# Self-attention start-up reworked: input load in parts, transposes streamed per tile, first key projection reordered, PSUM banks of early fills reassigned

A Trainium2 kernel in raw Bass, reviewed for correctness before it was run.

## The reference

~~~python
import numpy as np
import jax
import jax.numpy as jnp
def _softmax(x, axis=-1):
    return jax.nn.softmax(x, axis=axis)
def _gelu(x):
    return jax.nn.gelu(x, approximate=True)
def _silu(x):
    return jax.nn.silu(x)
def _sigmoid(x):
    return jax.nn.sigmoid(x)
def _layernorm(x, axis=-1, eps=1e-05):
    m = jnp.mean(x, axis=axis, keepdims=True)
    v = jnp.var(x, axis=axis, keepdims=True)
    return (x - m) / jnp.sqrt(v + eps)
def _scatter_add(tgt, idx, src, axis=0):
    return tgt.at[idx].add(src)
def _segment_sum(src, seg, n):
    return jax.ops.segment_sum(src, seg, n)
kernel_name = 'mk_decoder_preln_d1_seqx_r8_92bb44'
def setup_inputs(seed: int=0):
    np.random.seed(seed)
    _w = jnp.asarray
    def _rec_inputs():
        import jax
        import jax.numpy as jnp
        _rk = jax.random.key(seed)
        x = -0.0003929 + 0.9999 * jax.random.normal(jax.random.fold_in(_rk, 1), (8, 256, 256), jnp.float32)
        _lenS = 256 - jax.random.randint(jax.random.fold_in(_rk, 7), (8,), 0, max(1, 256 // 4) + 1, jnp.int32)
        _lenS2 = 64 - jax.random.randint(jax.random.fold_in(_rk, 8), (8,), 0, max(1, 64 // 4) + 1, jnp.int32)
        _ctx_1024P = jax.random.normal(jax.random.fold_in(_rk, 11), (8, 16, 128), jnp.float32)
        _ctx_1024c = jax.random.dirichlet(jax.random.fold_in(_rk, 511), 0.3 * jnp.ones((16,), jnp.float32), (8, 64))
        _ctx_1024t = jnp.einsum('bsk,bkd->bsd', _ctx_1024c, _ctx_1024P)
        _ctx_1024t = _ctx_1024t * jax.lax.rsqrt(jnp.mean(jnp.square(_ctx_1024t)) + 1e-12) * 0.953939
        ctx_1024 = -0.000494167 + 1.00018 * (_ctx_1024t + 0.3 * jax.random.normal(jax.random.fold_in(_rk, 611), (8, 64, 128), jnp.float32))
        _validS = jnp.arange(256)[None, :] < _lenS[:, None]
        _validS2 = jnp.arange(64)[None, :] < _lenS2[:, None]
        _causal = jnp.tril(jnp.ones((256, 256), dtype=bool))
        mask_BxS2_bf1 = jnp.ones((8, 64), dtype=bool)
        return (x, ctx_1024, mask_BxS2_bf1)
    x, ctx_1024, mask_BxS2_bf1 = _rec_inputs()
    def _L0_attn_setup():
        import jax, jax.numpy as jnp
        import numpy as np
        B, S, HID = (1, 512, 256)
        NH, NKV, D = (16, 4, 128)
        QPG = NH // NKV
        GROUP = (QPG + 2) * D
        TOTAL = NKV * GROUP
        key = jax.random.key(seed)
        k0, k1, k2 = jax.random.split(key, 3)
        x = jax.random.normal(k0, (B, S, HID), dtype=jnp.float32)
        weight_qkv = jax.random.normal(k1, (TOTAL, HID), dtype=jnp.float32) * 0.02
        weight_proj = jax.random.normal(k2, (HID, NH * D), dtype=jnp.float32) * 0.02
        return {'x': x, 'weight_qkv': weight_qkv, 'weight_proj': weight_proj}
    _L0_attn_all = _L0_attn_setup()
    _L0_attn_in = {k: v for k, v in _L0_attn_all.items() if k in ('weight_qkv', 'weight_proj')}
    del _L0_attn_all
    def _L0_xattn_setup():
        import jax, jax.numpy as jnp
        import numpy as np
        N_HEADS = 16
        N_KV_HEADS = 8
        HEAD_DIM = 128
        D_TEXT = 256
        D_VISION = 128
        GROUPS = N_HEADS // N_KV_HEADS
        key = jax.random.key(seed)
        ks = jax.random.split(key, 6)
        B, T_text, T_vis = (4, 256, 72)
        text_hidden = jax.random.normal(ks[0], (B, T_text, D_TEXT), dtype=jnp.float32)
        vision_tokens = jax.random.normal(ks[1], (B, T_vis, D_VISION), dtype=jnp.float32)
        vision_mask = jnp.ones((B, T_vis), dtype=bool)
        s = 0.02
        Wq = jax.random.normal(ks[2], (D_TEXT, N_HEADS * HEAD_DIM), dtype=jnp.float32) * s
        Wk = jax.random.normal(ks[3], (D_VISION, N_KV_HEADS * HEAD_DIM), dtype=jnp.float32) * s
        Wv = jax.random.normal(ks[4], (D_VISION, N_KV_HEADS * HEAD_DIM), dtype=jnp.float32) * s
        Wo = jax.random.normal(ks[5], (N_HEADS * HEAD_DIM, D_TEXT), dtype=jnp.float32) * s
        return {'text_hidden': text_hidden, 'vision_tokens': vision_tokens, 'vision_mask': vision_mask, 'Wq': Wq, 'Wk': Wk, 'Wv': Wv, 'Wo': Wo}
    _L0_xattn_all = _L0_xattn_setup()
    _L0_xattn_in = {k: v for k, v in _L0_xattn_all.items() if k in ('Wq', 'Wk', 'Wv', 'Wo')}
    del _L0_xattn_all
    def _L0_ffn_setup():
        import jax, jax.numpy as jnp
        import numpy as np
        NUM_EXPERTS = 8
        TOP_K = 2
        EMB = 256
        MLP = 512
        B, S = (4, 128)
        key = jax.random.key(seed)
        ks = jax.random.split(key, 5)
        scale_x = 1.0
        return {'x': jax.random.normal(ks[0], (B, S, EMB), dtype=jnp.float32), 'gate_kernel': jax.random.normal(ks[1], (EMB, NUM_EXPERTS), dtype=jnp.float32) / np.sqrt(EMB), 'w0_kernel': jax.random.normal(ks[2], (NUM_EXPERTS, EMB, MLP), dtype=jnp.float32) / np.sqrt(EMB), 'w1_kernel': jax.random.normal(ks[3], (NUM_EXPERTS, EMB, MLP), dtype=jnp.float32) / np.sqrt(EMB), 'wo_kernel': jax.random.normal(ks[4], (NUM_EXPERTS, MLP, EMB), dtype=jnp.float32) / np.sqrt(MLP)}
    _L0_ffn_all = _L0_ffn_setup()
    _L0_ffn_in = {k: v for k, v in _L0_ffn_all.items() if k in ('gate_kernel', 'w0_kernel', 'w1_kernel', 'wo_kernel')}
    del _L0_ffn_all
    return {'x': x, 'ctx_1024': ctx_1024, 'mask_BxS2_bf1': mask_BxS2_bf1, 'L0_attn_weight_qkv': _L0_attn_in['weight_qkv'], 'L0_attn_weight_proj': _L0_attn_in['weight_proj'], 'L0_xattn_Wq': _L0_xattn_in['Wq'], 'L0_xattn_Wk': _L0_xattn_in['Wk'], 'L0_xattn_Wv': _L0_xattn_in['Wv'], 'L0_xattn_Wo': _L0_xattn_in['Wo'], 'L0_ffn_gate_kernel': _L0_ffn_in['gate_kernel'], 'L0_ffn_w0_kernel': _L0_ffn_in['w0_kernel'], 'L0_ffn_w1_kernel': _L0_ffn_in['w1_kernel'], 'L0_ffn_wo_kernel': _L0_ffn_in['wo_kernel']}
def reference(x, ctx_1024, mask_BxS2_bf1, L0_attn_weight_qkv, L0_attn_weight_proj, L0_xattn_Wq, L0_xattn_Wk, L0_xattn_Wv, L0_xattn_Wo, L0_ffn_gate_kernel, L0_ffn_w0_kernel, L0_ffn_w1_kernel, L0_ffn_wo_kernel):
    import jax
    import jax.numpy as jnp
    def _L0_attn_ref(x, weight_qkv, weight_proj):
        import jax, jax.numpy as jnp
        import numpy as np
        B, S, HID = (1, 512, 256)
        NH, NKV, D = (16, 4, 128)
        QPG = NH // NKV
        GROUP = (QPG + 2) * D
        TOTAL = NKV * GROUP
        b, s, _ = x.shape
        qkv = jnp.einsum('bsh,ph->bsp', x, weight_qkv).reshape(b, s, NKV, GROUP)
        q = qkv[..., :QPG * D].reshape(b, s, NKV, QPG, D)
        k = qkv[..., QPG * D:(QPG + 1) * D]
        v = qkv[..., (QPG + 1) * D:]
        scale = 1.0 / jnp.sqrt(jnp.float32(D))
        scores = jnp.einsum('bsgqd,btgd->bgqst', q, k) * scale
        causal = jnp.tril(jnp.ones((s, s), dtype=bool))
        scores = jnp.where(causal, scores, jnp.finfo(scores.dtype).min)
        attn = jax.nn.softmax(scores, axis=-1)
        out = jnp.einsum('bgqst,btgd->bsgqd', attn, v)
        out = out.reshape(b, s, NH * D)
        return jnp.einsum('bse,he->bsh', out, weight_proj)
    def _L0_xattn_ref(text_hidden, vision_tokens, vision_mask, Wq, Wk, Wv, Wo):
        import jax, jax.numpy as jnp
        import numpy as np
        N_HEADS = 16
        N_KV_HEADS = 8
        HEAD_DIM = 128
        D_TEXT = 256
        D_VISION = 128
        GROUPS = N_HEADS // N_KV_HEADS
        B, T_text, _ = text_hidden.shape
        T_vis = vision_tokens.shape[1]
        scale = jnp.float32(np.sqrt(HEAD_DIM))
        q = (text_hidden @ Wq).reshape(B, T_text, N_HEADS, HEAD_DIM).transpose(0, 2, 1, 3)
        k = (vision_tokens @ Wk).reshape(B, T_vis, N_KV_HEADS, HEAD_DIM).transpose(0, 2, 1, 3)
        v = (vision_tokens @ Wv).reshape(B, T_vis, N_KV_HEADS, HEAD_DIM).transpose(0, 2, 1, 3)
        k = jnp.repeat(k, GROUPS, axis=1)
        v = jnp.repeat(v, GROUPS, axis=1)
        scores = jnp.einsum('bhtd,bhsd->bhts', q, k) / scale
        mask = vision_mask[:, None, None, :]
        scores = jnp.where(mask, scores, -jnp.inf)
        attn = jax.nn.softmax(scores, axis=-1)
        attn = jnp.nan_to_num(attn, nan=0.0)
        out = jnp.einsum('bhts,bhsd->bhtd', attn, v)
        out = out.transpose(0, 2, 1, 3).reshape(B, T_text, N_HEADS * HEAD_DIM)
        return out @ Wo
    def _L0_ffn_ref(x, gate_kernel, w0_kernel, w1_kernel, wo_kernel):
        import jax, jax.numpy as jnp
        import numpy as np
        NUM_EXPERTS = 8
        TOP_K = 2
        EMB = 256
        MLP = 512
        B, S = (4, 128)
        gate_logits = jnp.einsum('bsd,de->bse', x, gate_kernel)
        top_k_weights, top_k_indices = jax.lax.top_k(gate_logits, TOP_K)
        top_k_weights = jax.nn.softmax(top_k_weights.astype(jnp.float32), axis=-1).astype(x.dtype)
        one_hot = jax.nn.one_hot(top_k_indices, NUM_EXPERTS, dtype=x.dtype)
        combine = jnp.einsum('bsk,bske->bse', top_k_weights, one_hot)
        h0 = jnp.einsum('bsd,edm->bsem', x, w0_kernel)
        h1 = jnp.einsum('bsd,edm->bsem', x, w1_kernel)
        inter = jax.nn.silu(h0) * h1
        out = jnp.einsum('bse,bsem,emd->bsd', combine, inter, wo_kernel)
        return out
    x = x + _L0_attn_ref(_layernorm(x, axis=-1), L0_attn_weight_qkv, L0_attn_weight_proj)
    x = x + _L0_xattn_ref(_layernorm(x, axis=-1), ctx_1024, mask_BxS2_bf1, L0_xattn_Wq, L0_xattn_Wk, L0_xattn_Wv, L0_xattn_Wo)
    x = x + _L0_ffn_ref(_layernorm(x, axis=-1), L0_ffn_gate_kernel, L0_ffn_w0_kernel, L0_ffn_w1_kernel, L0_ffn_wo_kernel)
    return x
_drawn_inputs = setup_inputs
def setup_inputs(seed=0):
    import zlib
    import numpy as np
    out = dict(_drawn_inputs(seed))
    spreads = {}
    factors = {'L0_xattn_Wq': 4.371, 'L0_xattn_Wk': 3.76}
    for name, (base, spread) in spreads.items():
        noise = np.random.default_rng([zlib.crc32(name.encode()), seed]).standard_normal(out[name].shape)
        drawn = base * np.exp(spread * noise) if base else spread * noise
        out[name] = jnp.asarray(drawn.astype(out[name].dtype))
    for name, factor in factors.items():
        out[name] = (out[name] * factor).astype(out[name].dtype)
    return out
~~~

## The kernel before

This version passed the check below.

Parts that the change does not touch are left out, as marked.

~~~python
import math
from contextlib import ExitStack
import concourse.bass as bass
from concourse import mybir
F32 = mybir.dt.float32
F32R = mybir.dt.float32r
BF16 = mybir.dt.bfloat16
I32 = mybir.dt.int32
U8 = mybir.dt.uint8
ALU = mybir.AluOpType
ACT = mybir.ActivationFunctionType
AX_X = mybir.AxisListType.X
P = 128
EPS = 1e-5
NEG = -1e30
BIG = 3e38
BASE = 16512
class Split:
    def __init__(self, hi, lo):
        self.hi, self.lo = hi, lo
    def __getitem__(self, at):
        return Split(self.hi[at], self.lo[at])
# ... lines 23 to 27 left out
def mm3(pe, out, lhsT, rhs, first, last):
    pe.matmul(out, lhsT.hi, rhs.hi, start=first, stop=False, skip_group_check=True)
    pe.matmul(out, lhsT.hi, rhs.lo, start=False, stop=False, skip_group_check=True)
    return pe.matmul(out, lhsT.lo, rhs.hi, start=False, stop=last, skip_group_check=True)
class Common:
    pass
class Banks:
    def __init__(self):
        self.uses, self.at = {}, {}
    def use(self, bank, name):
        order = self.uses.setdefault(bank, [])
        order.append(name)
# ... lines 40 to 44 left out
def self_attention(nc, cm, w_qkv, w_proj):
    S, HID, NT, D, HC = cm.S, cm.HID, cm.NT, P, cm.HC
    NH = w_proj.shape[1]
    NKV = (w_qkv.shape[2] // D - NH) // 2
    QPG = NH // NKV
    PAIRS, TP, TT = cm.PAIRS, cm.TP, cm.TT
    SCALE = float(D) ** -0.5
    UNITS = 2 * NH
    GROUPS = UNITS // QPG
    ALL = PAIRS * UNITS
    CW = P + 2 * P
    AFTER = 9
    LAG = 3
    x_all, ident, bank = cm.x_all, cm.ident, cm.bank
    hole, wide, high_end = cm.Room(cm, "a", cm.Z_AT, cm.KEEP_AT), cm.Room(cm, "a", cm.W_AT + 16384, cm.WO_AT), \
        cm.Room(cm, "a", cm.WO_AT + 4096, cm.END)
    def sem(name):
        return cm.sems.enter_context(nc.semaphore("a_" + name))
    nobody = hole.tile("nobody", [P, cm.ROW])
    causal = hole.tile("causal", [P, CW])
    prob = hole.tile("prob", [P, 3, CW])
    negmax = hole.tile("negmax", [P, 4, 2])
    rowsum = hole.tile("rowsum", [P, 4, 2])
    rinv = hole.tile("rinv", [P, 4, 2])
    ln_stats = hole.tile("ln_stats", [P, TT, 6])
    ln_mv = hole.tile("ln_mv", [P, TT, 2])
    ln_var = hole.tile("ln_var", [P, TT])
    ln_rstd = hole.tile("ln_rstd", [P, TT])
    minus_half = hole.tile("minus_half", [P, TT])
    WqkvT = wide.split("WqkvT", [P, HC, (NH + 2 * NKV) * D])
    kT = wide.split("kT", [P, NKV, TP])
    qT = wide.split("qT", [P, QPG, 2, P])
    q_first = wide.tile("q_first", [P, QPG, 2, P])
    k_first = wide.tile("k_first", [P, NKV, 2, P])
    WprojT = wide.split("WprojT", [P, NH, HID])
    xn = cm.wk[:].rearrange("p (t k) -> p t k", t=TT)
    xnT = high_end.split("xnT", [P, HC, TP])
    stage = cm.Room(cm, "a", high_end.at, cm.END).tile("stage", [P, 6, 1024])
    v = high_end.split("v", [P, TT, NKV * D])
    oT = high_end.split("oT", [P, QPG, 2, P])
    pT = high_end.split("pT", [P, 3, QPG, P])
    masked = high_end.tile("masked", [P, 2, CW])
    K_AT, V_AT, Q_AT = 0, NKV * D, 2 * NKV * D
    W4 = QPG * D
    qkv = [slice(at, at + W4) for at in (K_AT, Q_AT, V_AT, Q_AT + W4, Q_AT + 2 * W4, Q_AT + 3 * W4)]
    proj = [slice(h, h + QPG) for h in range(0, NH, QPG)]
    PIECES = ["k", "q0", "v", "q1", "p0", "q2", "p1", "q3", "p2", "p3"]
    part = {n: WqkvT[:, :, at] for n, at in zip(("k", "q0", "v", "q1", "q2", "q3"), qkv)}
    part.update({"p%d" % i: WprojT[:, at, :] for i, at in enumerate(proj)})
    view = {n: w_qkv[:, :, at] for n, at in zip(("k", "q0", "v", "q1", "q2", "q3"), qkv)}
    view.update({"p%d" % i: w_proj[:, at, :] for i, at in enumerate(proj)})
    slots = [stage[:, i, :] for i in range(6)] + \
            [cm.WqT[:].rearrange("p h k -> p (h k)")[:, i * 1024:(i + 1) * 1024] for i in range(4)]
    staged = {n: slots[i].rearrange("p (a b) -> p a b", a=part[n].hi.shape[1]) for i, n in enumerate(PIECES)}
    split_at = {0: "q1", 3: "p0", 5: "q2", 9: "p1", 13: "q3", 17: "p2", 21: "p3"}
    full = {n: sem("full_" + n) for n in ("q", "t", "s0", "s1", "o0", "o1", "y0")}
    half = {n: sem("half_" + n) for n in ("q", "t", "o0", "o1", "y0")}
    free = {n: sem("free_" + n) for n in ("q", "t", "o0", "o1", "y0")}
    x_loaded, x_rest_loaded = sem("x_loaded"), sem("x_rest_loaded")
    w_loaded = {n: sem("w_loaded_" + n) for n in PIECES}
    w_hi, w_lo = sem("w_hi"), sem("w_lo")
    ident_made, mask_made, half_made = sem("ident_made"), sem("mask_made"), sem("half_made")
    nobody_made = sem("nobody_made")
    stats_done, var_ready, rstd_ready, xn_ready = sem("stats_done"), sem("var_ready"), sem("rstd_ready"), sem("xn_ready")
    masked_ready, exp_done = sem("masked_ready"), sem("exp_done")
    rinv_ready, prob_ready = sem("rinv_ready"), sem("prob_ready")
    y_full, x_updated = [sem("y_full0"), sem("y_full1")], [sem("x_updated0"), sem("x_updated1")]
    first = [(("xt", 0, 0), "q"), (("xt", 0, 1), "t"), (("k", 0, 0), "o0"), (("q", 0, 0, 0), "o1"),
             (("q", 0, 0, 1), "y0"), (("q", 0, 0, 2), "q")]
    within = {0: ("q", 0, 3), 1: ("v", 0), 2: ("v", 1), 5: ("v", 2), 10: ("k", 2), 17: ("k", 3),
              4: ("q", 1, 0), 6: ("q", 1, 1), 8: ("q", 1, 2), 9: ("q", 1, 3),
              12: ("q", 2, 0), 13: ("q", 2, 1), 14: ("q", 2, 2), 16: ("q", 2, 3),
              20: ("q", 3, 0), 21: ("q", 3, 1), 22: ("q", 3, 2), 24: ("q", 3, 3)}
    ahead = {26: ("k", 0), 28: ("q", 0, 0), 29: ("q", 0, 1), 30: ("q", 0, 2)}
    def fill_at(s):
        p, u = divmod(s, UNITS)
        if p < PAIRS and u in within:
            return within[u][:1] + (p,) + within[u][1:]
        if p + 1 < PAIRS and u in ahead:
            return ahead[u][:1] + (p + 1,) + ahead[u][1:]
        return None
    def late_fills_at(s):
        p, u = divmod(s, UNITS)
        if s == 2:
# ... lines 129 to 133 left out
        if p + 1 < PAIRS and u == 24:
            return [("xt", p + 1, 0), ("xt", p + 1, 1)]
        return []
    def fill_bank(s):
        return "o1" if s % 4 == 1 else "q"
    def unit(u):
        p, r = divmod(u, UNITS)
# ... lines 141 to 149 left out
    STEPS = ALL + AFTER
    banks = Banks()
    for name, b in first:
        banks.use(b, name)
    for s in range(STEPS):
        if s < ALL:
            banks.use(("s0", "s1")[s % 2], ("s", s))
        if fill_at(s):
            banks.use(fill_bank(s), fill_at(s))
        if pv_at(s) is not None:
            banks.use("o0", ("o", pv_at(s), 0))
            banks.use("o1", ("o", pv_at(s), 1))
        if t_at(s) is not None:
            banks.use("t", ("t", t_at(s)))
        for name in late_fills_at(s):
            banks.use("o1" if name == ("xt", name[1], 0) else "o0", name)
    def dst_of(name):
        what = name[0]
        if what == "xt":
            return xnT[:, name[2], :], TP
        if what == "k":
            return kT[:, name[2], :], TP
        if what == "v":
            return v[:, name[2], :], NKV * D
        if what == "q":
            return qT[:, name[3], :, :], TP
        if what == "o":
            return oT[:, :, name[2], :], QPG * P
        return pT[:, :, name[1] % QPG, :], CW
    def by_block(name):
        return bank[banks.bank(name)][:].rearrange("p (b h k) -> p b h k", b=2, h=2)
    def first_block(name):
        return k_first[:, name[2], :, :] if name[0] == "k" else q_first[:, name[3], :, :]
    def halves(n, name):
        seen = banks.uses[n][:banks.count(name)]
        return sum({"s": 0, "q": 2, "k": 2}.get(other[0], 1) for other in seen)
    x_v = cm.x.rearrange("b (t p) k -> p (b t) k", p=P)
    def attention_sync(sp):
        sp.dma_start(x_all[:, 0:TT, :], x_v[:, 0:TT, :]).then_inc(x_loaded, 16)
        for n in PIECES:
            sp.dma_start(staged[n], view[n]).then_inc(w_loaded[n], 16)
        sp.dma_start(x_all[:, TT:, :], x_v[:, TT:, :]).then_inc(x_rest_loaded, 16)
        sp.wait_ge(w_lo, len(PIECES))
        cm.load_cross_inputs(sp)
        sp.wait_ge(nobody_made, 2)
        sp.dma_start(cm.slots.rearrange("(n p) r -> p n r", p=P),
                     nobody[:].unsqueeze(1).to_broadcast([P, cm.slots.shape[0] // P, cm.ROW]))\
            .then_inc(cm.cleared, 16)
        sp.dma_start(cm.out[NT * P:, :], nobody[:, 0:HID]).then_inc(cm.cleared, 16)
        last = ("xt", PAIRS - 1, 1)
        sp.wait_ge(full[banks.bank(last)], banks.count(last))
        cm.load_cross_keys(sp)
    def attention_gpsimd(pool):
        pool.memset(ident[:], 0.0).then_inc(ident_made, 1)
        pool.memset(causal[:], 0.0).then_inc(mask_made, 1)
        pool.wait_ge(ident_made, 1)
        pool.affine_select(out=ident[:], in_=ident[:], compare_op=ALU.not_equal, fill=1.0, base=0,
                           pattern=[[-1, P]], channel_multiplier=1).then_inc(ident_made, 1)
        pool.memset(minus_half[:], -0.5).then_inc(half_made, 1)
        pool.wait_ge(mask_made, 1)
        for at in (0, 2 * P):
            pool.affine_select(out=causal[:, at:at + P], in_=causal[:, at:at + P], compare_op=ALU.is_ge,
                               fill=NEG, base=0, pattern=[[-1, P]], channel_multiplier=1)\
                .then_inc(mask_made, 1)
        pool.memset(nobody[:], 0.0).then_inc(nobody_made, 1)
# ... lines 215 to 231 left out
    def attention_scalar(act, tail):
        def high(name):
            n = banks.bank(name)
            dst, width = dst_of(name)
            src = bank[n][:, 0:width]
            if name[0] == "q":
                src = by_block(name)[:, :, 1, :]
            elif len(dst.hi.shape) == 3:
                src = src.rearrange("p (a b) -> p a b", a=dst.hi.shape[1])
            act.wait_ge(full[n], banks.count(name))
            act.activation(dst.hi, src, ACT.Copy).then_inc(half[n], 1)
            if name[0] in ("q", "k"):
                act.activation(first_block(name), by_block(name)[:, :, 0, :], ACT.Copy).then_inc(half[n], 1)
        def split_hi(n):
            act.wait_ge(w_loaded[n], 16)
            act.activation(part[n].hi, staged[n], ACT.Copy).then_inc(w_hi, 1)
        def exponential(u):
            act.wait_ge(masked_ready, 2 * (u + 1))
            if u >= 3:
                act.wait_ge(full["t"], banks.count(("t", u - 3)))
            for i, (a, b) in enumerate(((0, P), (P, CW))):
                act.activation(prob[:, u % 3, a:b], masked[:, u % 2, a:b], ACT.Exp, scale=-1.0,
# ... lines 254 to 279 left out
    def attention_vector(dve, tail):
        def low(name):
            n = banks.bank(name)
            dst, width = dst_of(name)
            src = bank[n][:, 0:width]
            if name[0] == "q":
                src = by_block(name)[:, :, 1, :]
            elif len(dst.lo.shape) == 3:
                src = src.rearrange("p (a b) -> p a b", a=dst.lo.shape[1])
            dve.wait_ge(half[n], halves(n, name))
            dve.tensor_tensor(dst.lo, src, dst.hi.bitcast(F32), ALU.subtract).then_inc(free[n], 1)
        splits = iter(range(len(PIECES)))
        def split_lo(n):
            dve.wait_ge(w_hi, next(splits) + 1)
            dve.tensor_tensor(part[n].lo, staged[n], part[n].hi.bitcast(F32), ALU.subtract).then_inc(w_lo, 1)
        def stats(p, t):
            dve.bn_stats(ln_stats[:, t, :], x_all[:, p * TT + t, :]).then_inc(stats_done, 1)
        def mean_and_variance(p):
            dve.wait_ge(stats_done, p * 2 * TT + TT)
            for t in range(TT):
                dve.bn_aggr(ln_mv[:, t, :], ln_stats[:, t, :]).then_inc(stats_done, 1)
            dve.wait_ge(stats_done, (p + 1) * 2 * TT)
            dve.tensor_scalar(ln_var[:], ln_mv[:, :, 1], EPS, None, ALU.add).then_inc(var_ready, 1)
        def normalize(p, t):
            dve.wait_ge(rstd_ready, p + 1)
            dve.tensor_scalar(xn[:, t, :], x_all[:, p * TT + t, :], ln_mv[:, t, 0:1], ln_rstd[:, t:t + 1],
                              ALU.subtract, ALU.mult).then_inc(xn_ready, 1)
        def invert(u):
            dve.wait_ge(exp_done, 2 * (u + 1))
            dve.reciprocal(rinv[:, u % 4, :], rowsum[:, u % 4, :]).then_inc(rinv_ready, 1)
        def residual(p, b):
            dve.wait_ge(y_full[b], p + 1)
            xt = x_all[:, p * TT + 2 * b:p * TT + 2 * b + 2, :]
            dve.tensor_tensor(xt, bank[("y0", "y1")[b]][:].rearrange("p (t k) -> p t k", t=2), xt, ALU.add)\
                .then_inc(x_updated[b], 1)
        dve.wait_ge(x_loaded, 16)
        for t in range(TT):
            stats(0, t)
        mean_and_variance(0)
        for t in range(TT):
            normalize(0, t)
        split_lo("k")
        low(first[0][0])
        low(first[1][0])
        split_lo("q0")
        low(first[2][0])
        split_lo("v")
        for name, _ in first[3:]:
            low(name)
        dve.wait_ge(mask_made, 3)
        for s in range(STEPS):
            p, r = divmod(s, UNITS)
            if 0 <= s - 2 < ALL:
# ... lines 333 to 335 left out
            if s < ALL:
                n = banks.bank(("s", s))
                dve.wait_ge(full[n], banks.count(("s", s)))
                for i, (a, b) in enumerate(((0, P), (P, CW))):
                    dve.tensor_tensor_reduce(masked[:, s % 2, a:b], bank[n][:, a:b], causal[:, a:b],
# ... lines 341 to 366 left out
    def attention_tensor(pe, tail):
        def wait_free(name):
            n, count = banks.at[name]
            if count == 1:
                return
            before = banks.uses[n][count - 2]
            if before[0] == "s":
                pe.wait_ge(masked_ready, 2 * (before[1] + 1))
            else:
                pe.wait_ge(free[n], count - 1)
        def copied(name):
            n, count = banks.at[name]
            pe.wait_ge(free[n], count)
        def fill(name):
            what, p = name[0], name[1]
            n = banks.bank(name)
            wait_free(name)
            if what == "xt":
                for t in range(TT):
                    ins = pe.transpose(bank[n][:, t * P:(t + 1) * P], xn[:, t, name[2] * P:(name[2] + 1) * P],
                                       ident[:])
            elif what == "v":
                t = name[2]
                for c in range(HC):
                    ins = mm3(pe, bank[n][:], xnT[:, c, t * P:(t + 1) * P], WqkvT[:, c, V_AT:Q_AT],
                              c == 0, c == HC - 1)
            else:
                col = K_AT + name[2] * D if what == "k" else Q_AT + (QPG * name[2] + name[3]) * D
                for c in range(HC):
                    ins = mm3(pe, bank[n][:], WqkvT[:, c, col:col + D], xnT[:, c, :], c == 0, c == HC - 1)
            ins.then_inc(full[n], 1)
        def scores(u):
            p, g, b, i = unit(u)
            n = banks.bank(("s", u))
            wait_free(("s", u))
            if b == 0:
                copied(("q", p, g, i))
                if i == 0:
                    copied(("k", p, g))
            pe.matmul(bank[n][:, 0:P], q_first[:, i, b, :], k_first[:, g, b, :], start=True, stop=True,
                      skip_group_check=True)
            mm3(pe, bank[n][:, P:CW], qT[:, i, b, :], kT[:, g, b * S:b * S + S], True, True).then_inc(full[n], 1)
        def transposes(u):
            pe.wait_ge(prob_ready, 2 * (u + 1))
            wait_free(("t", u))
            for j in range(3):
                ins = pe.transpose(bank["t"][:, j * P:(j + 1) * P], prob[:, u % 3, j * P:(j + 1) * P], ident[:])
            ins.then_inc(full["t"], 1)
        def values(G):
            p, g, b, _ = unit(G * QPG)
            copied(("t", G * QPG + QPG - 1))
            if g == 0:
                copied(("v", p, 2 * b))
                copied(("v", p, 2 * b + 1))
            vg = v[:, :, g * D:(g + 1) * D]
            wait_free(("o", G, 0))
            mm3(pe, bank["o0"][:], vg[:, 2 * b, :], pT[:, 0, :, :].view("p h q -> p (h q)"), True, True)\
                .then_inc(full["o0"], 1)
            wait_free(("o", G, 1))
            mm3(pe, bank["o1"][:], vg[:, 2 * b, :], pT[:, 1, :, :].view("p h q -> p (h q)"), True, False)
            mm3(pe, bank["o1"][:], vg[:, 2 * b + 1, :], pT[:, 2, :, :].view("p h q -> p (h q)"), False, True)\
                .then_inc(full["o1"], 1)
        def project(G, i):
            p, g, b, _ = unit(G * QPG)
            y = bank[("y0", "y1")[b]]
            if i == 0:
                copied(("o", G, 0))
                copied(("o", G, 1))
                if g == 0 and p > 0:
                    pe.wait_ge(x_updated[b], p)
            h = QPG * g + i
            for t in range(2):
                ins = mm3(pe, y[:, t * HID:(t + 1) * HID], oT[:, i, t, :], WprojT[:, h, :],
                          h == 0 and t == 0, h == NH - 1)
            if h == NH - 1:
                ins.then_inc(y_full[b], 1)
        pe.wait_ge(ident_made, 2)
        keep_busy(pe, bank["s0"][:, 0:P], ident[:], 20)
        pe.wait_ge(xn_ready, TT)
        fill(first[0][0])
        fill(first[1][0])
        copied(first[0][0])
        copied(first[1][0])
        pe.wait_ge(w_lo, 1)
        fill(first[2][0])
        pe.wait_ge(w_lo, 2)
        for name, _ in first[3:]:
            fill(name)
        pe.wait_ge(w_lo, 3)
        waits = {4: "q1", 8: "p0", 12: "q2", 16: "p1", 20: "q3", 24: "p2", 32: "p3"}
        for s in range(STEPS):
            if s in waits:
                pe.wait_ge(w_lo, PIECES.index(waits[s]) + 1)
            if s < ALL:
                scores(s)
            proj_now = proj_at(s)
            if proj_now and proj_now[1] > 0:
                project(*proj_now)
            name = fill_at(s)
            if name:
                if name[:1] == ("k",) and name[2] == 0:
                    copied(("xt", name[1], 0))
                    copied(("xt", name[1], 1))
                fill(name)
            tail(s)
            if proj_now and proj_now[1] == 0:
# ... lines 473 to 477 left out
            for name in late_fills_at(s):
                if name[0] == "xt":
                    pe.wait_ge(xn_ready, (name[1] + 1) * TT)
                fill(name)
    def bank_done(eng, n):
        if n in ("y0", "y1"):
            eng.wait_ge(x_updated[("y0", "y1").index(n)], PAIRS)
        elif n in ("s0", "s1"):
            eng.wait_ge(masked_ready, 2 * ALL)
        else:
            eng.wait_ge(free[n], len(banks.uses[n]))
    def projected(eng):
        last = max((s for s in range(ALL) if fill_at(s)))
        eng.wait_ge(full[banks.bank(fill_at(last))], banks.count(fill_at(last)))
    def transposed(eng):
        eng.wait_ge(full["t"], banks.count(("t", ALL - 1)))
    def summed(eng):
        eng.wait_ge(full["o1"], banks.count(("o", GROUPS * PAIRS - 1, 1)))
    cm.last_step = ALL - 1
    cm.bank_done, cm.projected, cm.transposed, cm.summed = bank_done, projected, transposed, summed
    cm.attention_sync, cm.attention_gpsimd, cm.attention_scalar = attention_sync, attention_gpsimd, attention_scalar
    cm.attention_vector, cm.attention_tensor = attention_vector, attention_tensor
class Order:
    def __init__(self):
        self.at, self.last, self.counts = {}, {}, {}
    def use(self, bank, name, who):
        full, half, free = self.counts.get(bank, (0, 0, 0))
        self.counts[bank] = (full + 1, half + (who == "both"), free + (who != ""))
        self.at[name] = (bank, who, self.counts[bank], self.last.get(bank))
        self.last[bank] = name
# ... lines 508 to 511 left out
    def full(self, name):
        return self.at[name][2][0]
    def half(self, name):
        return self.at[name][2][1]
    def free(self, name):
# ... lines 517 to 525 left out
def cross_and_experts(nc, cm, mask, Wq, Wk, Wv, Wo, gate, w0, w1, we):
    HID, NT, HC, PAIRS, TP, TT, S = cm.HID, cm.NT, cm.HC, cm.PAIRS, cm.TP, cm.TT, cm.S
    D = P
    S2 = mask.shape[1]
    NH = Wq.shape[1]
    NG = Wk.shape[1] // D
    KP = 2 * S2
    SCALE = float(D) ** -0.5
    HALF = NH // 2 * S2
    NJ = NH * S2 // P
    NM = NH // 4 * HC
    x_all, ident, bank, slots, out = cm.x_all, cm.ident, cm.bank, cm.slots, cm.out
    WqT, wk, ctxT, keep_u8 = cm.WqT, cm.wk, cm.ctxT, cm.keep_u8
    E, MLP = w0.shape[0], w0.shape[2]
    MC = MLP // P
    ROW = cm.ROW
    ID, WEIGHT = HID, HID + 1
    TOKENS = NT * P
    REGION = TOKENS
    EMPTY = E * REGION
    TILES = 2 * NT + E - 1
    LAST = TILES - 1
    NEVER = -3e38
    PEEL, UNROLL, ROWBUFS = E - 1, 4, 4
    GROUPS = [(p * TT, TT) for p in range(PAIRS - 1)] + [(NT - TT, TT // 2), (NT - TT // 2, TT // 2)]
    GL = len(GROUPS) - 1
    group_of = {first + i: g for g, (first, n) in enumerate(GROUPS) for i in range(n)}
    def sem(name):
        return cm.sems.enter_context(nc.semaphore("b_" + name))
    def room(at, end):
        return cm.Room(cm, "b", at, end)
    WE_CHUNKS = MC - 1
    WORK_AT = E * WE_CHUNKS * HID * 4
    TABLE_AT = WORK_AT + 2 * HID * 4 + HC * P * 4
    w_room = room(cm.W_AT + 16384, cm.WO_AT)
    wo = w_room.tile("wo", [P, NH, HID])
    VW_even = w_room.split("VW0", [P, NG, 2, HID])
    M = w_room.split("M", [P, HC, 2, NH, S2])
    VW = [VW_even, w_room.split("VW1", [P, NG, 2, HID])]
    wo_room = room(cm.WO_AT + 4096, cm.PT_HI_AT)
    kT = wo_room.tile("kT", [P, NG, KP])
    early = room(wo_room.at, wo_room.at + NG * KP * 4)
    keep = early.tile("keep", [P, PAIRS * KP])
    share = early.tile("share", [P, P])
    vT = wo_room.tile("vT", [P, NG, KP])
    wv = wo_room.tile("wv", [P, NG * D])
    xnT = wo_room.split("xnT", [P, HC, TP])
    pT_lo = wo_room.tile("pT_lo", [P, 2, NJ, P], F32R)
    pT = Split(room(cm.PT_HI_AT, cm.XN_AT).tile("pT_hi", [P, 2, NJ, P], F32R), pT_lo)
    xn = room(cm.XN_AT, cm.PROB_AT).tile("xn", [P, TT, HID])
    prob = room(cm.PROB_AT, cm.END).tile("prob", [P, 2, NH * S2])
    small = room(cm.SMALL_AT, cm.IDENT_AT)
    share_r = small.tile("share_r", [P, P], F32R)
    rowmax = small.tile("rowmax", [P, 2, NH])
    rowsum = small.tile("rowsum", [P, 2, NH])
    rinv = small.tile("rinv", [P, 2, NH])
    ln_stats = small.tile("ln_stats", [P, TT, 6])
    ln_mv = small.tile("ln_mv", [P, TT, 2])
    ln_var = small.tile("ln_var", [P, TT])
    ln_rstd = small.tile("ln_rstd", [P, TT])
    minus_half = small.tile("minus_half", [P, TT])
    g_stats = small.tile("g_stats", [P, TT, 6])
    g_mv = small.tile("g_mv", [P, TT, 2])
    g_var = small.tile("g_var", [P, TT])
    g_rstd = small.tile("g_rstd", [P, TT])
    g_shift = small.tile("g_shift", [P, TT])
    gate_w = small.tile("gate", [P, HC, E])
    experts = small.tile("experts", [P, TT, E])
    onehot = small.tile("onehot", [P, 2, TT, E])
    taken = small.tile("taken", [P, NT, E], BF16)
    sofar = small.tile("sofar", [P, E], BF16)
    sums = small.tile("sums", [P, E])
    earlier = small.tile("earlier", [P, P], BF16)
    ones = small.tile("ones", [P, P], BF16)
    top = small.tile("top", [P, 2, TT])
    chosen = small.tile("chosen", [P, TT])
    gap = small.tile("gap", [P, TT])
    gap_plus = small.tile("gap_plus", [P, TT])
    second = small.tile("second", [P, TT])
    pos = small.tile("pos", [P, 2, TT])
    pos_i = small.tile("pos_i", [P, len(GROUPS), 2, TT], I32)
    logits = small.tile("logits", [P, TT, E])
    work = small.tile("work", [P, TT, E])
    assert small.at <= TABLE_AT
    bias = room(small.at, cm.IDENT_AT).tile("bias", [P, PAIRS * KP], F32R)
    pair_bytes = TT * HID * 4
    packed_bytes = TT * ROW * 4
    zone_z = room(cm.Z_AT, cm.SMALL_AT).tile("packed_z", [P, TT, ROW])
    zone_x = room(0, packed_bytes).tile("packed_x", [P, TT, ROW])
    zone_y = room(packed_bytes, 2 * packed_bytes).tile("packed_y", [P, TT, ROW])
    zone_n = room(cm.XN_AT, cm.END).tile("packed_n", [P, TT, ROW])
# ... lines 617 to 619 left out
    rowsT = [room(at, cm.END).tile("rowsT%d" % g, [P, HC, n * P])
             for g, (at, (_, n)) in enumerate(zip(rowsT_at, GROUPS))]
    late = room(cm.CTX_AT, cm.Z_AT)
    steps_of = late.tile("steps_of", [P, E, NT])
    numbers = late.tile("numbers", [P, TILES])
    before = late.tile("before", [P, E, E])
    tiles_cmp = late.tile("tiles_cmp", [P, E, NT])
    tile_sums = late.tile("tile_sums", [P, E, E])
    tiles = late.tile("tiles", [P, E])
    start_of = late.tile("start_of", [P, E])
    end_of = late.tile("end_of", [P, E])
    base = late.tile("base", [P, E])
    table = room(cm.X_AT + 2 * pair_bytes, cm.X_AT + 3 * pair_bytes)
    begun = table.tile("begun", [P, TILES, E])
    passed = table.tile("passed", [P, TILES, E])
    place = table.tile("place", [P, TILES, E])
    expert_f = table.tile("expert_f", [P, TILES])
    row_f = table.tile("row_f", [P, TILES])
    late = room(TABLE_AT, cm.IDENT_AT)
    expert_of = late.tile("expert_of", [P, TILES], I32)
    row_of = late.tile("row_of", [P, TILES], I32)
    W_all = room(cm.W_AT, cm.WO_AT).tile("W", [P, 2 * E, 2, HC * MLP], F32R)
    W = Split(W_all[:, :, 0, :], W_all[:, :, 1, :])
    We_lo = room(cm.WO_AT, cm.PT_HI_AT).tile("We_lo", [P, E, MC, HID], F32R)
    We_hi = room(0, WORK_AT).tile("We_hi", [P, E, WE_CHUNKS, HID], F32R)
    We_hi_last = room(cm.PT_HI_AT, cm.XN_AT).tile("We_hi_last", [P, E, HID], F32R)
    loop = room(WORK_AT, TABLE_AT)
    y = loop.tile("y", [P, 2, HID])
    xT_hi = loop.tile("xT_hi", [P, HC, P], F32R)
    loop = room(cm.XN_AT, cm.END)
    rows = loop.tile("rows", [P, ROWBUFS, ROW])
    xT = Split(xT_hi, loop.tile("xT_lo", [P, HC, P], F32R))
    interT = loop.split("interT", [P, MC, P])
    inter = loop.tile("inter", [P, MLP])
# ... lines 654 to 684 left out
    MASK_AT = cm.last_step - 6
# ... lines 686 to 737 left out
    SLOTS = [(p, t) for p in range(PAIRS) for t in range(TT)] + [(PAIRS, 0), (PAIRS, 1)]
    ROT = {0: ("s0", "s1", "y1"), 1: ("q", "t", "y1")}
# ... lines 740 to 742 left out
    READER = {"k": "act", "v": "act", "rt": "act", "gate": "act", "rank": "dve", "count": "dve"}
    order = Order()
    def use_fill(name, banks, i):
        n = "y1" if name[0] in ("gate", "rank") else banks[i % len(banks)]
        order.use(n, name, READER.get(name[0], "both"))
# ... lines 748 to 806 left out
    with nc.Block() as block:
# ... lines 808 to 856 left out
        def _(pool):
# ... lines 858 to 871 left out
            def store_x(g):
# ... lines 873 to 876 left out
                pool.dma_start(out[first * P:(first + n) * P, :].rearrange("(t p) k -> p t k", p=P),
                              x_all[:, first:first + n, :]).then_inc(x_stored, 16)
            def ids(g):
                first, n = GROUPS[g]
# ... lines 881 to 917 left out
            pool.affine_select(earlier[:], ones[:], pattern=[[1, P]], base=-1, channel_multiplier=-1,
                               compare_op=ALU.is_ge, fill=0.0).then_inc(consts, 1)
            ids(0)
            for p, t in SLOTS:
# ... lines 922 to 926 left out
                if (p, t) == (3, 1):
                    group_power(2)
                    store_x(2)
                    pool.iota(before[:], pattern=[[1, E], [-1, E]], base=0, channel_multiplier=0,
                              allow_small_or_imprecise_dtypes=True).then_inc(late_consts, 1)
                    pool.iota(numbers[:], pattern=[[1, TILES]], base=0, channel_multiplier=0,
                              allow_small_or_imprecise_dtypes=True).then_inc(late_consts, 1)
                    pool.iota(steps_of[:], pattern=[[0, E], [P, NT]], base=0, channel_multiplier=0,
                              allow_small_or_imprecise_dtypes=True).then_inc(late_consts, 1)
                    pool.wait_ge(late_consts, 3)
                    pool.memset(steps_of[:, :, 0:1], -1.0).then_inc(late_consts, 1)
# ... lines 938 to 978 left out
        def _(act):
            def high(name):
# ... lines 981 to 992 left out
                act.activation(dst.hi if who == "both" else dst, src, ACT.Copy)\
                    .then_inc(half[n] if who == "both" else free[n], 1)
            def pack(g):
                first, n = GROUPS[g]
# ... lines 997 to 1017 left out
            def split_hi(*of):
                for i in of:
                    act.wait_ge(w_loaded[i // 2], 32)
                    act.activation(W.hi[:, i, :], W.lo[:, i, :].bitcast(F32), ACT.Copy).then_inc(w_hi, 1)
            def tile_highs(p, t):
                if earlier_tile(p, t, 1):
# ... lines 1024 to 1104 left out
        def _(dve):
            step = Steps()
            def low(name):
                n = order.bank(name)
                if order.who(name) == "both":
                    dst, src = dst_of(name)
                    dve.wait_ge(half[n], order.half(name))
                    dve.tensor_tensor(dst.lo, src, dst.hi.bitcast(F32), ALU.subtract).then_inc(free[n], 1)
            def split_lo(*of):
                for i in of:
# ... lines 1115 to 1128 left out
            def normalize(p):
                dve.wait_ge(rstd_ready, p + 1)
                for t in range(TT):
                    dve.tensor_scalar(xn[:, t, :], tile(p, t), ln_mv[:, t, 0:1], ln_rstd[:, t:t + 1],
                                      ALU.subtract, ALU.mult).then_inc(xn_ready, 1)
            def softmax_shift(p, t):
                q, heads = p * TT + t, NH // 2
# ... lines 1136 to 1405 left out
        def _(pe):
            def wait_free(name):
# ... lines 1408 to 1414 left out
                else:
                    pe.wait_ge(free[order.bank(prior)], order.free(prior))
            def copied(name):
                pe.wait_ge(free[order.bank(name)], order.free(name))
            def fill(name):
                what, p, i = name
                n = order.bank(name)
                wait_free(name)
                if what == "xt":
                    if i == 0:
                        pe.wait_ge(xn_ready, (p + 1) * TT)
                    for t in range(TT):
                        ins = pe.transpose(bank[n][:, t * P:(t + 1) * P], xn[:, t, i * P:(i + 1) * P], ident[:])
# ... lines 1428 to 1505 left out
            def scores(p, t):
# ... lines 1507 to 1515 left out
                for j in range(2):
# ... lines 1517 to 1523 left out
                    pe.matmul(bank[n][:].rearrange("p (h s) -> p h s", s=S2), share_r[:], masked,
                              start=False, stop=True, skip_group_check=True).then_inc(full[n], 1)
            def transposes(p, t):
                pe.wait_ge(prob_ready, p * TT + t + 1)
# ... lines 1528 to 1578 left out
            keep_busy(pe, bank[IT_BANK][:, 0:P], ident[:], 44)
            def xt(q, j):
                n = j // ROWBUFS + 1
                pe.wait_ge(rows_loaded[j % ROWBUFS], 16 * n if q is None else q * 16 + 16 * n)
# ... lines 1583 to 1587 left out
            def expert(q, j):
                return pe.value_load(expert_of[0:1, bass.ds(count(q, j), 1)], min_val=0, max_val=E - 1)
            def hidden(q, j, e, half_of, banks, done):
                for c in range(HC):
                    w = Split(*[a[:, bass.ds(e * 2 + half_of, 1), c * MLP:(c + 1) * MLP]
# ... lines 1593 to 1648 left out
class Room:
# ... lines 1650 to 1657 left out
    def split(self, name, shape):
        return Split(self.tile(name + "_hi", shape, F32R), self.tile(name + "_lo", shape, F32R))
def decoder_layer(nc, x, ctx_in, mask, w_qkv, w_proj, Wq, Wk, Wv, Wo, gate, w0, w1, wo, out):
# ... lines 1661 to 1684 left out
    with ExitStack() as ctx:
        cm.sems = ctx
        cm.bank = {n: ctx.enter_context(nc.psum_tensor("bank_" + n, [P, 512], F32))
                   for n in ("q", "t", "s0", "s1", "o0", "o1", "y0", "y1")}
        cm.x_all = Room(cm, "x", cm.X_AT, cm.CTX_AT).tile("all", [P, cm.NT, cm.HID])
        cm.ident = Room(cm, "x", cm.IDENT_AT, cm.W_AT).tile("ident", [P, P])
        cm.slots = nc.dram_tensor("slots", [E * tokens + P, cm.ROW], F32).ap()
        cross_width = cm.PAIRS * 2 * mask.shape[1]
        cm.WqT = Room(cm, "x", cm.W_AT, cm.WO_AT).tile("WqT", [P, Wq.shape[1], cm.HID])
        cm.wk = Room(cm, "x", cm.WO_AT, cm.END).tile("wk", [P, Wk.shape[1]])
        cm.ctxT = Room(cm, "x", cm.CTX_AT, cm.Z_AT).tile("ctxT", [P, cross_width])
        cm.keep_u8 = Room(cm, "x", cm.KEEP_AT, cm.IDENT_AT).tile("keep_u8", [P, cross_width], U8)
        cm.cross_loaded = ctx.enter_context(nc.semaphore("cross_loaded"))
        cm.cleared = ctx.enter_context(nc.semaphore("cleared"))
# ... lines 1699 to 1707 left out
_INS = ['x', 'ctx_1024', 'mask_BxS2_bf1', 'L0_attn_weight_qkv', 'L0_attn_weight_proj', 'L0_xattn_Wq', 'L0_xattn_Wk',
        'L0_xattn_Wv', 'L0_xattn_Wo', 'L0_ffn_gate_kernel', 'L0_ffn_w0_kernel', 'L0_ffn_w1_kernel',
        'L0_ffn_wo_kernel']
_TOKENS, _SPARE = 8 * 256, 128
_OUTS = [((_TOKENS + _SPARE, 256), 'float32')]
# ... lines 1713 to 1726 left out
def kernel(**inputs):
# ... lines 1728 to 1734 left out
    for name in _INS:
# ... lines 1736 to 1739 left out
        args.append(nc.dram_tensor(f"in_{name}_dram", a.shape, _mybir.dt.from_np(a.dtype), kind="ExternalInput").ap())
    for i, (shape, dtype) in enumerate(_OUTS):
        dt = _mybir.dt.from_np(_np.dtype(dtype))
        args.append(nc.dram_tensor(f"out_{i}_dram", shape, dt, kind="ExternalOutput").ap())
# ... lines 1744 to 1747 left out
~~~

## The change

The change shortens the time before the first attention scores. The first pair's rows arrive in two DMAs so that layer-norm statistics can begin on the first half, and TensorE transposes each normalised tile as soon as it is ready. The first key projection issues its products with the high part of `xnT` as soon as ScalarE has written it, and leaves the low-part products until VectorE has finished. Two early fills move to other PSUM banks.

~~~diff
--- before.py
+++ after.py
@@ -109,9 +109,9 @@
     masked_ready, exp_done = sem("masked_ready"), sem("exp_done")
     rinv_ready, prob_ready = sem("rinv_ready"), sem("prob_ready")
     y_full, x_updated = [sem("y_full0"), sem("y_full1")], [sem("x_updated0"), sem("x_updated1")]
     first = [(("xt", 0, 0), "q"), (("xt", 0, 1), "t"), (("k", 0, 0), "o0"), (("q", 0, 0, 0), "o1"),
-             (("q", 0, 0, 1), "y0"), (("q", 0, 0, 2), "q")]
+             (("q", 0, 0, 1), "y0"), (("q", 0, 0, 2), "t")]
     within = {0: ("q", 0, 3), 1: ("v", 0), 2: ("v", 1), 5: ("v", 2), 10: ("k", 2), 17: ("k", 3),
               4: ("q", 1, 0), 6: ("q", 1, 1), 8: ("q", 1, 2), 9: ("q", 1, 3),
               12: ("q", 2, 0), 13: ("q", 2, 1), 14: ("q", 2, 2), 16: ("q", 2, 3),
               20: ("q", 3, 0), 21: ("q", 3, 1), 22: ("q", 3, 2), 24: ("q", 3, 3)}
@@ -161,9 +161,9 @@
             banks.use("o1", ("o", pv_at(s), 1))
         if t_at(s) is not None:
             banks.use("t", ("t", t_at(s)))
         for name in late_fills_at(s):
-            banks.use("o1" if name == ("xt", name[1], 0) else "o0", name)
+            banks.use("o1" if name in (("xt", name[1], 0), ("v", 0, 3)) else "o0", name)
     def dst_of(name):
         what = name[0]
         if what == "xt":
             return xnT[:, name[2], :], TP
@@ -184,9 +184,11 @@
         seen = banks.uses[n][:banks.count(name)]
         return sum({"s": 0, "q": 2, "k": 2}.get(other[0], 1) for other in seen)
     x_v = cm.x.rearrange("b (t p) k -> p (b t) k", p=P)
     def attention_sync(sp):
-        sp.dma_start(x_all[:, 0:TT, :], x_v[:, 0:TT, :]).then_inc(x_loaded, 16)
+        for half_of in range(2):
+            at = slice(half_of * TT // 2, (half_of + 1) * TT // 2)
+            sp.dma_start(x_all[:, at, :], x_v[:, at, :]).then_inc(x_loaded, 16)
         for n in PIECES:
             sp.dma_start(staged[n], view[n]).then_inc(w_loaded[n], 16)
         sp.dma_start(x_all[:, TT:, :], x_v[:, TT:, :]).then_inc(x_rest_loaded, 16)
         sp.wait_ge(w_lo, len(PIECES))
@@ -311,10 +313,11 @@
             dve.wait_ge(y_full[b], p + 1)
             xt = x_all[:, p * TT + 2 * b:p * TT + 2 * b + 2, :]
             dve.tensor_tensor(xt, bank[("y0", "y1")[b]][:].rearrange("p (t k) -> p t k", t=2), xt, ALU.add)\
                 .then_inc(x_updated[b], 1)
-        dve.wait_ge(x_loaded, 16)
         for t in range(TT):
+            if t % (TT // 2) == 0:
+                dve.wait_ge(x_loaded, 16 * (2 * t // TT + 1))
             stats(0, t)
         mean_and_variance(0)
         for t in range(TT):
             normalize(0, t)
@@ -394,8 +397,29 @@
                 col = K_AT + name[2] * D if what == "k" else Q_AT + (QPG * name[2] + name[3]) * D
                 for c in range(HC):
                     ins = mm3(pe, bank[n][:], WqkvT[:, c, col:col + D], xnT[:, c, :], c == 0, c == HC - 1)
             ins.then_inc(full[n], 1)
+        def first_rows():
+            for t in range(TT):
+                pe.wait_ge(xn_ready, t + 1)
+                for c in range(HC):
+                    n = banks.bank(("xt", 0, c))
+                    ins = pe.transpose(bank[n][:, t * P:(t + 1) * P], xn[:, t, c * P:(c + 1) * P], ident[:])
+                    if t == TT - 1:
+                        ins.then_inc(full[n], 1)
+        def first_keys():
+            n = banks.bank(("k", 0, 0))
+            w = WqkvT[:, :, K_AT:K_AT + D]
+            for c in range(HC):
+                xt = banks.bank(("xt", 0, c))
+                pe.wait_ge(half[xt], halves(xt, ("xt", 0, c)))
+                pe.matmul(bank[n][:], w.hi[:, c, :], xnT.hi[:, c, :], start=c == 0, stop=False, skip_group_check=True)
+                pe.matmul(bank[n][:], w.lo[:, c, :], xnT.hi[:, c, :], start=False, stop=False, skip_group_check=True)
+            for c in range(HC):
+                copied(("xt", 0, c))
+                ins = pe.matmul(bank[n][:], w.hi[:, c, :], xnT.lo[:, c, :], start=False, stop=c == HC - 1,
+                                skip_group_check=True)
+            ins.then_inc(full[n], 1)
         def scores(u):
             p, g, b, i = unit(u)
             n = banks.bank(("s", u))
             wait_free(("s", u))
@@ -441,15 +465,11 @@
             if h == NH - 1:
                 ins.then_inc(y_full[b], 1)
         pe.wait_ge(ident_made, 2)
         keep_busy(pe, bank["s0"][:, 0:P], ident[:], 20)
-        pe.wait_ge(xn_ready, TT)
-        fill(first[0][0])
-        fill(first[1][0])
-        copied(first[0][0])
-        copied(first[1][0])
+        first_rows()
         pe.wait_ge(w_lo, 1)
-        fill(first[2][0])
+        first_keys()
         pe.wait_ge(w_lo, 2)
         for name, _ in first[3:]:
             fill(name)
         pe.wait_ge(w_lo, 3)
~~~

## The check

The check is the build for the chip, then a run in the instruction-level simulator with its race detector on. The run must end, and the outputs must be finite and agree with the reference within bounds. The ways it can end:

A. it passes
B. a data race: two accesses to the same memory (SBUF, PSUM or DRAM) that nothing orders, a PSUM bank conflict among them
C. a semaphore race: a wait that different increments can meet, or an increment or clear that is not ordered with a wait and can change what the wait sees
D. deadlock or hang: instructions wait on each other for ever, whether the build finds the cycle, the simulator stops, or the run times out
E. NaN or inf turns up in an output or on the way
F. wrong values: finite, but they differ from the reference by more than the check allows
G. a read of memory that was never written or still holds another tile's data, or an access out of bounds
H. the build refuses the kernel: no space, an operand or instruction that the hardware rules do not allow, or a check of the builder such as low-precision accumulation
I. the chip stops the program with an error

## The review, before the run

**Split x load (least trusted).** `attention_sync` now issues two DMAs back to back, both with `.then_inc(x_loaded, 16)`. SP waits for nothing between them. VectorE waits `16 * (2 * t // TT + 1)`. With TT = 4 that is 16 at t = 0 and 32 at t = 2.

The 32 is sound, because it needs every increment of both transfers. The 16 is not. Both DMAs are in flight when VectorE waits, and the semaphore ends at 32. The value 16 can come from the first DMA alone, the second alone, or a mix such as 10 + 6.

The Trainium skill's page "DMA: Bandwidth & Descriptors" says that DMAs on one queue do not complete in order, and that a shared semaphore can reach an earlier transfer's count through a later transfer's increments. So `stats(0, 0)` may read `x_all[:, 0, :]` before it has landed. Being on the same SP queue does not help.

The old code had one DMA and one wait of 16. For its other input loads the kernel keeps separate semaphores (`x_rest_loaded`, `w_loaded[n]`) or waits for the full sum (`w_loaded[i // 2], 32`). No line here orders the two halves. Two semaphores would do it.

**`first_rows`.** `pe.wait_ge(xn_ready, t + 1)` counts increments from VectorE's `normalize` alone, in t order, so tile t is written. `full[n]` rises once per bank, after the t = 3 transpose, as `banks.count` of 1 expects. `keep_busy` uses `s0`, so it does not touch these banks.

**`first_keys`.** `w_lo >= 1` covers both parts of the key weights. `half[xt] >= halves(...)` is 1 on each of `q` and `t`, raised by ScalarE's copy into `xnT.hi`. The `xnT.lo` products follow `copied(("xt", 0, c))`, which is VectorE's `free`. The start flag is set only on the first matmul into `o0`, and stop only on the last. All products cover the same 512 columns, and the same six appear in another order. Numerics are safe.

**`("q", 0, 0, 2)` to bank `t`.** Its `wait_free` asks `free["t"] >= 1`, raised by the low copy of `("xt", 0, 1)`. The first probability transpose then asks `free["t"] >= 2`. Bank `t` carries halves of 1, then 2, then 1 per `t` use, and `halves` computes this from names. `exponential` uses `banks.count(("t", u - 3))`, which shifts with the new use. Bank `q` loses one use in the same bookkeeping.

**`("v", 0, 3)` to `o1`.** Order on the bank should be `q(0,0,0)`, `v(0,0)` at step 1, this fill, then `v(0,2)` at step 5. Registration follows fill, values, late fills, which matches the visible TensorE order. `wait_free` needs the low copy of `("v", 0, 0)`. If VectorE made that copy only after a score TensorE had not yet issued, the two would block. The step bodies of ScalarE and VectorE are not shown, so a small deadlock risk remains.

**Other checks.**
- Slices 0:2 and 2:4 cover the four tiles and nothing twice.
- Later first fills read `xnT.lo` after `first_keys` has waited for both copies.
- Bank `y0` is unchanged.
- The new DMAs have the old dtypes and partition layout, so a build refusal is unlikely.
- The only new chance of unwritten data is the early statistics read. The ambiguous wait is its cause.

Chances: A 15%, B 6%, C 70%, D 4%, E 1%, F 1%, G 2%, H 1%, I 0%.

Forecast: C

## The result

The version failed with a semaphore race.

~~~text
SemaphoreRace: DVE (I-3096) waits for semaphore $119 a_x_loaded >= 16, which can be met by SP (I-175) (incremented it to 16) and also by SP (I-176) (incremented it to 32): on hardware the wait may pass after either.
~~~

## The repair

A later version passed the same check. Against the failing version:

~~~diff
--- before.py
+++ after.py
@@ -94,19 +94,19 @@
     view = {n: w_qkv[:, :, at] for n, at in zip(("k", "q0", "v", "q1", "q2", "q3"), qkv)}
     view.update({"p%d" % i: w_proj[:, at, :] for i, at in enumerate(proj)})
     slots = [stage[:, i, :] for i in range(6)] + \
             [cm.WqT[:].rearrange("p h k -> p (h k)")[:, i * 1024:(i + 1) * 1024] for i in range(4)]
     staged = {n: slots[i].rearrange("p (a b) -> p a b", a=part[n].hi.shape[1]) for i, n in enumerate(PIECES)}
     split_at = {0: "q1", 3: "p0", 5: "q2", 9: "p1", 13: "q3", 17: "p2", 21: "p3"}
     full = {n: sem("full_" + n) for n in ("q", "t", "s0", "s1", "o0", "o1", "y0")}
     half = {n: sem("half_" + n) for n in ("q", "t", "o0", "o1", "y0")}
     free = {n: sem("free_" + n) for n in ("q", "t", "o0", "o1", "y0")}
-    x_loaded, x_rest_loaded = sem("x_loaded"), sem("x_rest_loaded")
+    x_loaded, x_rest_loaded = [sem("x_loaded%d" % i) for i in range(2)], sem("x_rest_loaded")
     w_loaded = {n: sem("w_loaded_" + n) for n in PIECES}
     w_hi, w_lo = sem("w_hi"), sem("w_lo")
     ident_made, mask_made, half_made = sem("ident_made"), sem("mask_made"), sem("half_made")
     nobody_made = sem("nobody_made")
     stats_done, var_ready, rstd_ready, xn_ready = sem("stats_done"), sem("var_ready"), sem("rstd_ready"), sem("xn_ready")
     masked_ready, exp_done = sem("masked_ready"), sem("exp_done")
     rinv_ready, prob_ready = sem("rinv_ready"), sem("prob_ready")
     y_full, x_updated = [sem("y_full0"), sem("y_full1")], [sem("x_updated0"), sem("x_updated1")]
     first = [(("xt", 0, 0), "q"), (("xt", 0, 1), "t"), (("k", 0, 0), "o0"), (("q", 0, 0, 0), "o1"),
@@ -181,19 +181,19 @@
     def first_block(name):
         return k_first[:, name[2], :, :] if name[0] == "k" else q_first[:, name[3], :, :]
     def halves(n, name):
         seen = banks.uses[n][:banks.count(name)]
         return sum({"s": 0, "q": 2, "k": 2}.get(other[0], 1) for other in seen)
     x_v = cm.x.rearrange("b (t p) k -> p (b t) k", p=P)
     def attention_sync(sp):
         for half_of in range(2):
             at = slice(half_of * TT // 2, (half_of + 1) * TT // 2)
-            sp.dma_start(x_all[:, at, :], x_v[:, at, :]).then_inc(x_loaded, 16)
+            sp.dma_start(x_all[:, at, :], x_v[:, at, :]).then_inc(x_loaded[half_of], 16)
         for n in PIECES:
             sp.dma_start(staged[n], view[n]).then_inc(w_loaded[n], 16)
         sp.dma_start(x_all[:, TT:, :], x_v[:, TT:, :]).then_inc(x_rest_loaded, 16)
         sp.wait_ge(w_lo, len(PIECES))
         cm.load_cross_inputs(sp)
         sp.wait_ge(nobody_made, 2)
         sp.dma_start(cm.slots.rearrange("(n p) r -> p n r", p=P),
                      nobody[:].unsqueeze(1).to_broadcast([P, cm.slots.shape[0] // P, cm.ROW]))\
             .then_inc(cm.cleared, 16)
@@ -310,19 +310,19 @@
             dve.wait_ge(exp_done, 2 * (u + 1))
             dve.reciprocal(rinv[:, u % 4, :], rowsum[:, u % 4, :]).then_inc(rinv_ready, 1)
         def residual(p, b):
             dve.wait_ge(y_full[b], p + 1)
             xt = x_all[:, p * TT + 2 * b:p * TT + 2 * b + 2, :]
             dve.tensor_tensor(xt, bank[("y0", "y1")[b]][:].rearrange("p (t k) -> p t k", t=2), xt, ALU.add)\
                 .then_inc(x_updated[b], 1)
         for t in range(TT):
             if t % (TT // 2) == 0:
-                dve.wait_ge(x_loaded, 16 * (2 * t // TT + 1))
+                dve.wait_ge(x_loaded[2 * t // TT], 16)
             stats(0, t)
         mean_and_variance(0)
         for t in range(TT):
             normalize(0, t)
         split_lo("k")
         low(first[0][0])
         low(first[1][0])
         split_lo("q0")
         low(first[2][0])
~~~

## Why

**The fault.** The old kernel loaded the first pair's rows with one DMA and waited once, `dve.wait_ge(x_loaded, 16)`. The change loads them with two DMAs that increment the same semaphore:

`sp.dma_start(x_all[:, at, :], x_v[:, at, :]).then_inc(x_loaded, 16)`

TT is 4, since `xt` fills one 512-column bank with TT transposes of 128 columns. The slices are therefore 0:2 and 2:4. SP issues both transfers with no wait between them, so both can be in flight at once. The semaphore ends at 32.

VectorE waits inside the statistics loop with `dve.wait_ge(x_loaded, 16 * (2 * t // TT + 1))`. The guard `t % (TT // 2) == 0` holds at t = 0 and t = 2. At t = 0 the threshold is 16 * (0 + 1) = 16. At t = 2 it is 16 * (4 // 4 + 1) = 32.

The threshold of 32 equals the sum of every increment the semaphore receives, so it can pass only after both transfers. The threshold of 16 is half the sum. It was meant for the first transfer, but nothing ties it to that one.

The tool's message is this arithmetic. The wait it names, `a_x_loaded >= 16`, is the one at t = 0, because that is the only wait for 16 on this semaphore. The two SP instructions, which take the value to 16 and to 32, are the two trips of the `half_of` loop, the only places that increment it. If some of the second DMA's increments arrive before all of the first's, the wait can pass and `stats(0, 0)` can read `x_all[:, 0, :]` before the first DMA has fully delivered it. `stats(0, 1)` has no wait of its own and is exposed in the same way. From t = 2 on, both halves have landed.

**The repair.** All three edited places serve one purpose. `x_loaded` becomes a list of two semaphores, the DMA increments `x_loaded[half_of]`, and the wait becomes `dve.wait_ge(x_loaded[2 * t // TT], 16)`. The index is 0 at t = 0 and 1 at t = 2, and slice 0:2 holds tiles 0 and 1 while slice 2:4 holds tiles 2 and 3. Each semaphore now has one DMA and a final value of 16, so each wait needs the full count of exactly the transfer it guards.

This is a cure, not a way to silence the check: the missing relation between a wait and a particular transfer now exists. It also keeps the early start on the first half. Waiting for 32 before t = 0 would also be sound, but it would give up that early start (not run).

**What had nothing to do with it.** The repair leaves alone `first_rows`, `first_keys`, the move of `("q", 0, 0, 2)` to bank `t` and the move of `("v", 0, 3)` to bank `o1`. The repaired version passes with all four in place, so none of them breaks the check.

**What is not settled.** No run shows the wrong order happening with stale data. The message reports that the order is possible, and the failing version's output values are not shown.

## On a chip

It can do harm: the "DMA: Bandwidth & Descriptors" page of the Trainium skill says that DMAs on one queue need not finish in order, and it reports stale reads measured on trn2 when two DMAs in flight shared a semaphore. Here the code could then compute the layer-norm statistics of tiles 0 and 1 partly from whatever those SBUF bytes held before, and nothing in the code shown would report it. How often that would happen for this kernel is not shown.

## The review in hindsight

The review named both the fault and the letter. The deciding step was to set each threshold against the total that the semaphore receives: "The 32 is sound, because it needs every increment of both transfers. The 16 is not." It also closed the tempting excuse, that both DMAs share the SP queue, and it proposed two semaphores, which is what the repair does.

It left a small deadlock chance on the `o1` move because the step bodies of ScalarE and VectorE are left out. The repaired run, which keeps that move, shows no such deadlock. No real flaw stands out.

## What to carry to other kernels

When one DMA is cut into several so that a consumer can start early, list every increment its semaphore can receive while the transfers are in flight together. A wait for the full sum cannot pass before every one of them has arrived; a wait for a partial sum names no particular transfer, even when one engine issues them all in order. Give each part that is waited for separately its own semaphore.
